# Adjacency count build: two destination halves packed into 16-bit words, with one completion signal per set

A Trainium2 kernel in raw Bass, reviewed for correctness before it was run.

## The reference

~~~python
import numpy as np
import jax
import jax.numpy as jnp
def _softmax(x, axis=-1):
    return jax.nn.softmax(x, axis=axis)
def _gelu(x):
    return jax.nn.gelu(x, approximate=True)
def _silu(x):
    return jax.nn.silu(x)
def _sigmoid(x):
    return jax.nn.sigmoid(x)
def _layernorm(x, axis=-1, eps=1e-05):
    m = jnp.mean(x, axis=axis, keepdims=True)
    v = jnp.var(x, axis=axis, keepdims=True)
    return (x - m) / jnp.sqrt(v + eps)
def _scatter_add(tgt, idx, src, axis=0):
    return tgt.at[idx].add(src)
def _segment_sum(src, seg, n):
    return jax.ops.segment_sum(src, seg, n)
kernel_name = 'mk_gnn_preln_d1_gnn_r8_af5081'
def setup_inputs(seed: int=0):
    np.random.seed(seed)
    _w = jnp.asarray
    def _rec_inputs():
        import jax
        import jax.numpy as jnp
        _gk = jax.random.key(seed)
        x = -0.000202 + 1 * jax.random.normal(jax.random.fold_in(_gk, 1), (12500, 128), jnp.float32)
        src = jax.random.randint(jax.random.fold_in(_gk, 2), (200000,), 0, 12500, jnp.int32)
        dst = jax.random.randint(jax.random.fold_in(_gk, 3), (200000,), 0, 12500, jnp.int32)
        _o = jnp.argsort(dst, stable=True)
        src = src[_o]
        dst = dst[_o]
        return (x, src, dst)
    x, src, dst = _rec_inputs()
    def _L0_gnn_setup():
        import jax, jax.numpy as jnp
        import numpy as np
        N, E, F, H, L = (6250, 75000, 128, 128, 5)
        key = jax.random.key(seed)
        ks = jax.random.split(key, 16)
        s = 1.0 / np.sqrt(H)
        u = lambda k, shape: jax.random.uniform(k, shape, jnp.float32, -s, s)
        return {'x': jax.random.normal(ks[0], (N, F), jnp.float32), 'edge_index': jax.random.randint(ks[1], (2, E), 0, N, jnp.int64), 'enc_w1': u(ks[2], (H, F)), 'enc_b1': u(ks[3], (H,)), 'enc_w2': u(ks[4], (H, H)), 'enc_b2': u(ks[5], (H,)), 'conv_w': u(ks[6], (L, H, H)), 'gru_wih': u(ks[7], (3 * H, H)), 'gru_whh': u(ks[8], (3 * H, H)), 'gru_bih': u(ks[9], (3 * H,)), 'gru_bhh': u(ks[10], (3 * H,)), 'dec_w1': u(ks[11], (H, H)), 'dec_b1': u(ks[12], (H,)), 'dec_w2': u(ks[13], (F, H)), 'dec_b2': u(ks[14], (F,))}
    _L0_gnn_all = _L0_gnn_setup()
    _L0_gnn_in = {k: v for k, v in _L0_gnn_all.items() if k in ('enc_w1', 'enc_b1', 'enc_w2', 'enc_b2', 'conv_w', 'gru_wih', 'gru_whh', 'gru_bih', 'gru_bhh', 'dec_w1', 'dec_b1', 'dec_w2', 'dec_b2')}
    del _L0_gnn_all
    return {'x': x, 'src': src, 'dst': dst, 'L0_gnn_enc_w1': _L0_gnn_in['enc_w1'], 'L0_gnn_enc_b1': _L0_gnn_in['enc_b1'], 'L0_gnn_enc_w2': _L0_gnn_in['enc_w2'], 'L0_gnn_enc_b2': _L0_gnn_in['enc_b2'], 'L0_gnn_conv_w': _L0_gnn_in['conv_w'], 'L0_gnn_gru_wih': _L0_gnn_in['gru_wih'], 'L0_gnn_gru_whh': _L0_gnn_in['gru_whh'], 'L0_gnn_gru_bih': _L0_gnn_in['gru_bih'], 'L0_gnn_gru_bhh': _L0_gnn_in['gru_bhh'], 'L0_gnn_dec_w1': _L0_gnn_in['dec_w1'], 'L0_gnn_dec_b1': _L0_gnn_in['dec_b1'], 'L0_gnn_dec_w2': _L0_gnn_in['dec_w2'], 'L0_gnn_dec_b2': _L0_gnn_in['dec_b2']}
def reference(x, src, dst, L0_gnn_enc_w1, L0_gnn_enc_b1, L0_gnn_enc_w2, L0_gnn_enc_b2, L0_gnn_conv_w, L0_gnn_gru_wih, L0_gnn_gru_whh, L0_gnn_gru_bih, L0_gnn_gru_bhh, L0_gnn_dec_w1, L0_gnn_dec_b1, L0_gnn_dec_w2, L0_gnn_dec_b2):
    import jax
    import jax.numpy as jnp
    def _L0_gnn_ref(x, edge_index, enc_w1, enc_b1, enc_w2, enc_b2, conv_w, gru_wih, gru_whh, gru_bih, gru_bhh, dec_w1, dec_b1, dec_w2, dec_b2):
        import jax, jax.numpy as jnp
        import numpy as np
        N, E, F, H, L = (6250, 75000, 128, 128, 5)
        src, dst = (edge_index[0], edge_index[1])
        n_nodes = x.shape[0]
        h = jnp.maximum(x @ enc_w1.T + enc_b1, 0.0) @ enc_w2.T + enc_b2
        def step(h, w):
            m = h @ w
            agg = jax.ops.segment_sum(m[src], dst, num_segments=n_nodes)
            gi = agg @ gru_wih.T + gru_bih
            gh = h @ gru_whh.T + gru_bhh
            ir, iz, i_n = jnp.split(gi, 3, axis=1)
            hr, hz, h_n = jnp.split(gh, 3, axis=1)
            r = jax.nn.sigmoid(ir + hr)
            z = jax.nn.sigmoid(iz + hz)
            n = jnp.tanh(i_n + r * h_n)
            return ((1.0 - z) * n + z * h, None)
        h, _ = jax.lax.scan(step, h, conv_w)
        h = jnp.maximum(h, 0.0)
        out = jnp.maximum(h @ dec_w1.T + dec_b1, 0.0) @ dec_w2.T + dec_b2
        return jax.nn.sigmoid(out)
    edge_index = jnp.stack([src, dst])
    h = jnp.maximum(_layernorm(x, axis=-1), 0.0)
    x = x + _L0_gnn_ref(h, edge_index, L0_gnn_enc_w1, L0_gnn_enc_b1, L0_gnn_enc_w2, L0_gnn_enc_b2, L0_gnn_conv_w, L0_gnn_gru_wih, L0_gnn_gru_whh, L0_gnn_gru_bih, L0_gnn_gru_bhh, L0_gnn_dec_w1, L0_gnn_dec_b1, L0_gnn_dec_w2, L0_gnn_dec_b2)
    return x
_drawn_inputs = setup_inputs
def setup_inputs(seed=0):
    import zlib
    import numpy as np
    out = dict(_drawn_inputs(seed))
    spreads = {}
    factors = {'L0_gnn_enc_w1': 3.444,
     'L0_gnn_enc_b1': 5.835,
     'L0_gnn_enc_w2': 3.867,
     'L0_gnn_enc_b2': 9.198,
     'L0_gnn_conv_w': 4.2,
     'L0_gnn_gru_wih': 2.715,
     'L0_gnn_gru_whh': 21.298,
     'L0_gnn_gru_bih': 200.0,
     'L0_gnn_gru_bhh': 200.0,
     'L0_gnn_dec_b1': 8.0,
     'L0_gnn_dec_b2': 4.985}
    for name, (base, spread) in spreads.items():
        noise = np.random.default_rng([zlib.crc32(name.encode()), seed]).standard_normal(out[name].shape)
        drawn = base * np.exp(spread * noise) if base else spread * noise
        out[name] = jnp.asarray(drawn.astype(out[name].dtype))
    for name, factor in factors.items():
        out[name] = (out[name] * factor).astype(out[name].dtype)
    return out
~~~

## The kernel before

This version passed the check below.

Parts that the change does not touch are left out, as marked.

~~~python
from contextlib import ExitStack
import concourse.bass as bass
from concourse import mybir
P = 128
F32 = mybir.dt.float32
F32R = mybir.dt.float32r
BF16 = mybir.dt.bfloat16
FP16 = mybir.dt.float16
U8 = mybir.dt.uint8
I16 = mybir.dt.int16
I32 = mybir.dt.int32
ALU = mybir.AluOpType
ACT = mybir.ActivationFunctionType
AX_X = mybir.AxisListType.X
N_NODES = 12500
N_EDGES = 200000
LAYERS = 5
H = 128
EPS = 1e-5
X_PARTS = 4
CHUNK = 512
J = CHUNK // P
CHUNKS = -(-N_NODES // CHUNK)
LAST = CHUNKS - 1
LAST_J = -(-(N_NODES - LAST * CHUNK) // P)
NODES_PAD = LAST * CHUNK + LAST_J * P
BLOCKS = NODES_PAD // P
TILES = -(-N_EDGES // P)
GT = 8
GROUPS = -(-TILES // GT)
GROUP_NODES = NODES_PAD // GROUPS
TILE_NODES = GROUP_NODES // GT
MARGIN = 64
ROWS = P
WINDOW = GROUP_NODES + 2 * MARGIN
PLACE = 2 * H
OLD = WINDOW - GROUP_NODES
STEPS = CHUNK // GROUP_NODES
ITER_TILES = STEPS * GT
TAIL_GROUPS = GROUPS - LAST * STEPS
SLOTS = 4
TILE_COLS = CHUNKS * ITER_TILES
GROUP_COLS = CHUNKS * STEPS
SUM_COLS = CHUNK + MARGIN
DENSE_CHUNKS = 13
PAIRS = LAST - DENSE_CHUNKS
EARLY = 12
FIRST_PAIRS = 6
FIRST_STRIPS = (7, 8, 9, 10, 11, 6)
PIECE = 7
PIECES = BLOCKS // PIECE
UNITS = ((0, 4), (4, 7))
FIRST_PORTIONS = ((0, 2, 3, 4, 5, 6, 1), (0, 1, 2, 4, 5, 3, 6))
AHEAD, FRONT = (0, 6), (8, 12)
LIGHT = 7
STEP_PIECES = ((0, 1), (2,), (3, 4), (5, 6), (7, 8), (9,), (10, 11), (12, 13))
PORTIONS = PIECES // 2
PORTION = 2 * PIECE
STRIP_UNITS = PIECES * len(UNITS)
RING_UNITS = 2 * len(UNITS)
SUB = 4
SUBS = DENSE_CHUNKS * CHUNK // SUB
QUARTER = 128
QUARTERS = CHUNK // QUARTER
SET = 4
SET_PAIRS = SET // 2
PAIR_NODES = 2 * SUB
CHUNK_PAIRS = CHUNK // PAIR_NODES
CHUNK_SETS = CHUNK_PAIRS // SET_PAIRS
STEP_SETS = CHUNK_SETS // STEPS
G_LAST = 7
SETS = DENSE_CHUNKS * CHUNK_SETS
BUILD_STEPS = GROUPS - EARLY * STEPS
HOTS = 3
LAYER_STEPS = GROUPS - DENSE_CHUNKS * STEPS
LAYER_PIECES = DENSE_CHUNKS * PIECES
Q_PAIRS = QUARTER // PAIR_NODES
KEYS = BLOCKS * SUB
GRAIN = 16
WIN_ROWS = N_EDGES // GRAIN + 8
FIRST_COLS = -(-TILE_COLS // P)
KEY_BANKS = -(-2 * DENSE_CHUNKS * P // CHUNK)
def cuts(n, parts):
    return [(n * i + parts - 1) // parts for i in range(parts + 1)]
X_AT = cuts(LAST, X_PARTS)
assert GROUP_NODES * GROUPS == NODES_PAD and GROUPS % SLOTS == 0 and STEPS == 2 * SLOTS and TAIL_GROUPS == SLOTS
assert PLACE + WINDOW + ROWS // 2 <= CHUNK
assert MARGIN <= GROUP_NODES and TILE_NODES * GT == GROUP_NODES and LAST - EARLY == EARLY and DENSE_CHUNKS == EARLY + 1
assert PIECE * PIECES == BLOCKS and PIECES % 2 == 0 and KEYS <= CHUNK and KEYS < 2048
assert sorted(sum(STEP_PIECES, ())) == list(range(PIECES)) and LAST % (2 * X_PARTS) == 0
W_ENC1, W_ENC2, W_IH, W_HH, W_DEC1, W_DEC2, W_CONV = 0, 1, 2, 5, 8, 9, 10
W_BLOCKS = W_CONV + LAYERS
B_ENC1, B_ENC2, B_IH, B_HH, B_DEC1 = 0, 1, 2, 5, 8
B_COLS = 9
R, Z, N = 0, 1, 2
DUMP_ROWS = P
G_STEPS = 11
N_LOADS = 4
N_EDGE_LOADS = 4
N_CONSTS = 14
N_FLAGS = 5
def tiles_of(c, s):
    return min(GT, TILES - (c * STEPS + s) * GT) if isinstance(c, int) else GT
def sets_to(step):
    return min(SETS, -(-SETS * (step + 1) // (BUILD_STEPS - 3)))
def in_stages(*stages, between=None):
    for number in range(CHUNKS + len(stages) - 1):
        for s in reversed(range(len(stages))):
            chunk = number - s
            if stages[s] and 0 <= chunk <= LAST:
                stages[s](chunk, LAST_J if chunk == LAST else J)
        if between:
            between(number)
def wait(engine, semaphore, value):
    if not isinstance(value, int) or value > 0:
        engine.wait_ge(semaphore, value)
class Stage:
    def __init__(self, number):
        self.number = number
        self.layer = max(0, number - 1)
        self.building, self.first_strips = number == 0, number == 1
        self.c0 = EARLY if self.building else 0 if self.first_strips else DENSE_CHUNKS
        first = (0, 0) if self.first_strips else (self.c0 - 1, STEPS - 1)
        end = (FIRST_PAIRS, 0) if self.first_strips else (LAST, TAIL_GROUPS - 1)
        self.n_strips = 0 if self.building else FIRST_PAIRS if self.first_strips else DENSE_CHUNKS
        self.groups = [divmod(g, STEPS) for g in range(first[0] * STEPS + first[1], end[0] * STEPS + end[1] + 1)]
        self.halves = 2 * (end[0] + 1) - (2 * first[0] + first[1] // SLOTS)
        self.staged = end[0] + 1 - first[0]
        self.moves = FIRST_PAIRS + 1 if self.first_strips else LAST - self.c0
# ... lines 130 to 148 left out
    def pieces_at(self, step):
        before = AHEAD[min(1, self.layer - 1)] if step < 0 else self.pieces_to(step - 1)
        return [divmod(m, PIECES) for m in range(before, self.pieces_to(step))]
    def strip_end(self, i):
        return next(t for t in range(-1, LAYER_STEPS) if self.pieces_to(t) >= (i + 1) * PIECES)
# ... lines 154 to 189 left out
def gnn(nc, x, src, dst, dst_next, firsts, group_firsts, dst_rows, windows, weights, biases, dec_b2, out):
    table = [nc.dram_tensor(f"table{i}", (NODES_PAD, 2 * H), F32, kind="Internal").ap() for i in range(2)]
    states = nc.dram_tensor("states", (CHUNKS, P, CHUNK), F32, kind="Internal").ap()
    adjacency = nc.dram_tensor("adjacency", (4 * DENSE_CHUNKS, P, BLOCKS * QUARTER), U8, kind="Internal").ap()
    sums = nc.dram_tensor("sums", (NODES_PAD + DUMP_ROWS, H), F32, kind="Internal").ap()
# ... lines 195 to 201 left out
    with ctx:
        def sb(name, shape, dt=F32):
            return ctx.enter_context(nc.sbuf_tensor(name, shape, dt))
        def ps(name):
            return ctx.enter_context(nc.psum_tensor(name, [P, CHUNK], F32))
        def sem(name):
            return ctx.enter_context(nc.semaphore(name))
# ... lines 209 to 243 left out
        room = early_room.enter_context(nc.sbuf_tensor("room", [P, ROOM], F32))
# ... lines 245 to 250 left out
        taken = [0]
        def carve(elements, dt=F32, size=4):
            at = taken[0]
            taken[0] += (elements * size + 3) // 4
# ... lines 255 to 327 left out
        four_ps = ctx.enter_context(nc.psum_tensor("four_ps", [P, 4 * CHUNK], F32))
# ... lines 329 to 381 left out
        hot = sem("hot")
        built = sem("built")
        counts_out = sem("counts_out")
        counts_stored = [sem("counts_stored0"), sem("counts_stored1")]
        raw_loaded = [sem("raw_loaded0"), sem("raw_loaded1")]
        expanded = sem("expanded")
        unit_used = sem("unit_used")
        parts_loaded = [sem(f"parts_loaded{i}") for i in range(PORTIONS)]
        strip_out = sem("strip_out")
        relu_ready = sem("relu_ready")
        dec1_done = sem("dec1_done")
# ... lines 393 to 422 left out
        def _(sp):
            for to, of in ((dst_i, dst), (first_i, firsts), (group_firsts_i, group_firsts), (dst_next_all, dst_next)):
                sp.dma_start(to, of).then_inc(edges_loaded, 16)
            for i in range(X_PARTS):
                a, e = X_AT[i] * J, (X_AT[i + 1] * J if i < X_PARTS - 1 else BLOCKS)
# ... lines 428 to 463 left out
                sp.dma_start(h_old[buffer][:, 0:j * P], states[c, :, 0:j * P]).then_inc(h_loaded[buffer], 16)
            def new_state(layer, v, n, c, j):
                if layer < LAYERS - 1:
                    store_state(c, j, gru, 5 * v + 5)
                else:
                    load_x(n, c, j)
            def new_table(layer, v, n, c, j):
                if layer < LAYERS - 1:
                    store_table((layer + 1) % 2, v + CHUNKS, c, j)
                else:
                    store_out(n, c, j)
            def store_quarter(q):
                sp.wait_ge(counts_out, (q + 1) * Q_PAIRS)
                sp.dma_start(adjacency[q, :, :], quarter_counts[:, q % 2, :]).then_inc(counts_stored[q % 2], 16)
            def load_piece(k, i, p):
                wait(sp, expanded, (i + k.strips) * STRIP_UNITS + (p - 2) * len(UNITS) + len(UNITS))
                turn(i)
                at = k.piece(i, p) * PIECE * QUARTER
                rows = adjacency.rearrange("(i q) p e -> i p q e", q=4)[k.strip_chunk(i), :, :, at:at + PIECE * QUARTER]
                sp.dma_start(raw[:, p % 2, :, :], rows).then_inc(raw_loaded[p % 2], 16)
            def load_portion(layer, portion, stored):
                sp.wait_ge(table_stored, 16 * (CHUNKS * layer + stored + 1))
                a = portion * PORTION
                sp.dma_start(parts[:, a:a + PORTION, :, :].rearrange("p k i f -> p k (i f)").bitcast(F32),
                             table[layer % 2][a * P:(a + PORTION) * P, :].rearrange("(k p) f -> p k f", p=P)).then_inc(parts_loaded[portion], 16)
            def last_chunk_of(portion):
                return min(LAST, ((portion + 1) * PORTION - 1) // J)
            def building(k):
                sp.wait_ge(state_stored, 16 * CHUNKS)
                sp.wait_ge(keys_out, KEY_BANKS)
                for portion in range(QUARTERS + 1):
                    load_portion(0, portion, LAST)
                load_old(EARLY, J, 0, None)
                for step in range(BUILD_STEPS):
                    i, s = divmod(step, STEPS)
                    v = i + (k.v - 1)
                    for quarter in range(QUARTERS * DENSE_CHUNKS):
                        if sets_to(step - 1) < (quarter + 1) * Q_PAIRS // SET_PAIRS <= sets_to(step):
                            store_quarter(quarter)
                    if s == 3 and i > 0:
                        new_state(0, v, None, i + (EARLY - 1), J)
                        load_old(i + EARLY, LAST_J if i + EARLY == LAST else J, 0, v)
                    if s == 5 and i > 0:
                        new_table(0, v, None, i + (EARLY - 1), J)
                new_table(0, k.v + EARLY - 1, None, LAST - 1, J)
                for u in range(2):
                    sp.wait_ge(counts_stored[u], 16 * QUARTERS // 2 * DENSE_CHUNKS)
                for p in range(2):
                    load_piece(Stage(1), 0, p)
                for portion in range(QUARTERS + 1, PORTIONS):
# ... lines 514 to 568 left out
            def layers(k):
# ... lines 570 to 572 left out
                def load_after(i, p):
                    i, p = divmod(i * PIECES + p + 2, PIECES)
                    if i < DENSE_CHUNKS:
                        load_piece(k, i, p)
# ... lines 577 to 714 left out
        def _(act):
            for to, of in ((src_i, src), (w[:, :], weights), (b[:, :], biases), (b2_row, dec_b2)):
                act.dma_start(to, of).then_inc(loaded, 16)
            act.wait_ge(ln_var, 1)
            nc.scalar.activation(ln_b, ln_b, ACT.Sqrt).then_inc(ln_std, 1)
# ... lines 720 to 738 left out
            def first_table(c, j):
                act.wait_ge(table_sum, c + 1)
                wait(act, first_tables_stored[c % 2], c // 2 * 16)
                nc.scalar.activation(first_halves[c % 2][:, 0:j, 0, :], by_tile(table_ps, j), ACT.Copy).then_inc(table_hi, 1)
            in_stages(take_transposes, take_first, take_second, first_table)
            for i in range(KEY_BANKS):
                act.wait_ge(keys_turned, i + 1)
                n = min(CHUNK, 2 * SUBS - i * CHUNK)
                nc.scalar.activation(edge_keys[:, i * CHUNK:i * CHUNK + n], key_ps[i % 2][:, 0:n], ACT.Copy).then_inc(keys_out, 1)
            def gates(v, j):
                n = j * P
# ... lines 750 to 758 left out
            def make_table(v, j, rows=table_ps):
                act.wait_ge(table_sum, v + (CHUNKS + 1))
                act.wait_ge(table_stored, 16 * (v + CHUNKS))
                nc.scalar.activation(by_half[:, 0:j, 0, :], by_tile(rows, j), ACT.Copy).then_inc(table_hi, 1)
            def relu_state(v, n, j):
                act.wait_ge(gru, 5 * v + 5)
                wait(act, dec1_done, n)
                nc.scalar.activation(relu_h[:, 0:j * P], h_new[:, 0:j * P], ACT.Relu).then_inc(relu_ready, 1)
            def relu_first(n, j):
                act.wait_ge(dec1_done, n + 1)
                wait(act, dec2_done, n)
                nc.scalar.activation(decT[:, 0:j * P], table_ps[:, 0:j * P], ACT.Relu, bias=b[:, B_DEC1:B_DEC1 + 1]).then_inc(decT_ready, 1)
            def sigmoid_out(n, j):
                act.wait_ge(dec_biased, n + 1)
                nc.scalar.activation(out_stage[:, 0:j * P], out_stage[:, 0:j * P], ACT.Sigmoid).then_inc(dec_sig, 1)
            def count_edges(q):
                quarter = q // Q_PAIRS
                u = quarter % 2
                if q % Q_PAIRS == 0 and quarter > 1:
                    act.wait_ge(counts_stored[u], 16 * (quarter // 2))
                act.wait_ge(built, q + 1)
                at = q % Q_PAIRS * PAIR_NODES
                to = quarter_counts[:, u, :].rearrange("p (k d) -> p k d", d=QUARTER)[:, :, at:at + PAIR_NODES]
                of = four_banks[:, q % 2 * 2:q % 2 * 2 + 2, 0:KEYS]
                nc.scalar.activation(to.rearrange("p k (b d) -> p b k d", d=SUB), of.rearrange("p b (k d) -> p b k d", d=SUB),
                                     ACT.Copy).then_inc(counts_out, 1)
            def building(k):
                for step in range(BUILD_STEPS):
                    i, s = divmod(step, STEPS)
                    v = i + (k.v - 1)
                    if i > 0 and s == 3:
                        candidate(v, J)
                    for q in range(sets_to(step - 1) * SET_PAIRS, sets_to(step) * SET_PAIRS):
                        count_edges(q)
                    if i > 0 and s == 1:
                        gates(v, J)
                    if i > 0 and s == 4:
                        make_table(v, J, r_ps)
                make_table(k.v + EARLY - 1, J, r_ps)
            def expand(k, i, p):
                for u, (a, e) in enumerate(UNITS):
                    unit = k.unit(i, p, u)
                    act.wait_ge(raw_loaded[p % 2], k.pieces_loaded(i, p))
                    wait(act, unit_used, unit - (RING_UNITS - 1))
                    of = raw[:, p % 2, :, a * QUARTER:e * QUARTER].rearrange("p q (k d) -> p k q d", d=QUARTER)
                    to = counts[:, p % 2, a:e, :].rearrange("p k (q d) -> p k q d", d=QUARTER)
                    nc.scalar.activation(to, of, ACT.Copy).then_inc(expanded, 1)
            def strip_done(k, i):
                act.wait_ge(unit_used, (i + k.strips + 1) * STRIP_UNITS)
                nc.scalar.activation(strip_sum[:, :], strip_ps[:, :], ACT.Copy).then_inc(strip_out, 1)
            def chunk_step(layer, t, v, n, j):
                last_layer = layer == LAYERS - 1
                if t == 1:
                    gates(v, j)
                if t == 2:
                    candidate(v, j)
                if t == 3 and last_layer:
                    relu_state(v, n, j)
                if t == 4:
                    (relu_first(n, j) if last_layer else make_table(v, j))
                if t == 6 and last_layer:
                    sigmoid_out(n, j)
# ... lines 821 to 898 left out
        def _(dve):
# ... lines 900 to 940 left out
            done(ops.tensor_scalar(ln_b, ln_b, 1.0 / H, EPS, ALU.mult, ALU.add))
            ops.scalar_tensor_tensor(out=ln_b, in0=ln_a, scalar=0.25, in1=ln_b, op0=ALU.mult, op1=ALU.add).then_inc(ln_var, 1)
            dve.wait_ge(ln_std, 1)
            done(ops.reciprocal(rstd, ln_b))
            def normalize(c, j):
                wait(dve, transposed, c)
                for t in range(j):
                    at = c * J + t
                    one = bass.ds(at, 1)
                    last = ops.tensor_scalar(x_norm[:, t * H:(t + 1) * H], x_rows[:, bass.ds(at * H, H)],
                                             mean[:, one], rstd[:, one], ALU.subtract, ALU.mult)
                last.then_inc(normed, 1)
            def first_low_halves(c, j):
                dve.wait_ge(table_hi, c + 1)
# ... lines 955 to 1029 left out
            def select(k, c, s):
# ... lines 1031 to 1033 left out
                ops.tensor_tensor(selection[:, s % 2, 0:n, :], on_each(cols_ps[s % 2].bitcast(BF16), n),
                                  along(dst_stage[:, at:at + n], ROWS), ALU.is_equal).then_inc(selected, 1)
            def select_next(k, c, s, end):
                if s + 1 < STEPS:
# ... lines 1038 to 1046 left out
            def combine(k, c, s):
                g = c * STEPS + (k.group + s)
                wait(dve, placed, g)
                ops.tensor_scalar(place[:, :], numbers[:, :], place_cols[:, bass.ds(c * STEPS + s, 1)], None, ALU.is_equal)
                dve.wait_ge(summed, g + 1)
                ops.tensor_reduce(rows[:, :], agg_ps[s % 2][:, 0:2 * H].rearrange("p (i f) -> p f i", i=2), AX_X, ALU.add).then_inc(combined, 1)
# ... lines 1053 to 1096 left out
            def before_candidate(v, j, hn=hn_ps, i_n=r_ps):
# ... lines 1098 to 1101 left out
                ops.scalar_tensor_tensor(out=pre_n[:, 0:n], in0=hn[:, 0:n], scalar=b[:, B_HH + N:B_HH + N + 1],
                                         in1=gate_r[:, 0:n], op0=ALU.add, op1=ALU.mult).then_inc(gru, 1)
                dve.wait_ge(gru, 5 * v + 1)
                dve.wait_ge(gates_ps, 4 * v + 4)
                ops.tensor_tensor(pre_n[:, 0:n], pre_n[:, 0:n], i_n[:, 0:n], ALU.add).then_inc(gru, 1)
            def after_candidate(layer, v, n, j, h):
                to = j * P
                dve.wait_ge(cand, v + 1)
                if layer == LAYERS - 1:
                    wait(dve, dec2_done, n)
                ops.tensor_tensor(diff[:, 0:to], h[:, 0:to], gate_n[:, 0:to], ALU.subtract).then_inc(gru, 1)
                dve.wait_ge(gru, 5 * v + 3)
                dve.wait_ge(gates_rz, 2 * v + 2)
                ops.tensor_tensor(diff[:, 0:to], diff[:, 0:to], gate_z[:, 0:to], ALU.mult).then_inc(gru, 1)
                dve.wait_ge(gru, 5 * v + 4)
                if layer < LAYERS - 1:
                    dve.wait_ge(table_sum, v + CHUNKS)
                    dve.wait_ge(state_stored, 16 * (v + CHUNKS))
                else:
                    dve.wait_ge(state_stored, 16 * CHUNKS * LAYERS)
                    dve.wait_ge(table_sum, CHUNKS * LAYERS)
                    wait(dve, relu_ready, n)
                ops.tensor_tensor(h_new[:, 0:to], diff[:, 0:to], gate_n[:, 0:to], ALU.add).then_inc(gru, 1)
            def add_bias(n, j):
                dve.wait_ge(dec2_done, n + 1)
                dve.wait_ge(table_stored, 16 * CHUNKS * LAYERS)
                wait(dve, out_stored, 16 * n)
                ops.tensor_tensor(by_tile(out_stage, j), by_tile(dec_ps, j), on_each(b2_all[:, :], j), ALU.add).then_inc(dec_biased, 1)
            def add_x(n, j):
                dve.wait_ge(dec_sig, n + 1)
                dve.wait_ge(x_again, 16 * (n + 1))
                ops.tensor_tensor(out_stage[:, 0:j * P], out_stage[:, 0:j * P], x_stage[:, 0:j * P], ALU.add).then_inc(out_ready, 1)
            def one_hots(m):
                wait(dve, built, (m - HOTS + 1) * SET_PAIRS)
                for t in range(SET):
                    at = m * SET + t
                    ops.tensor_scalar(key_hot[m % HOTS][:, t, :], key_cols, edge_keys[:, at:at + 1], None, ALU.is_equal)
                    last = ops.tensor_scalar(low_hot[m % HOTS][:, t, :], key_cols[:, 0:P], edge_keys[:, SUBS + at:SUBS + at + 1], None, ALU.is_equal)
                last.then_inc(hot, 1)
            def building(k):
                c0 = k.c0
                dve.wait_ge(keys_out, KEY_BANKS)
                for cols in cols_ps:
                    ops.tensor_copy(cols, numbers[:, 0:ROWS].bitcast(F32)).then_inc(cols_there, 1)
                dve.wait_ge(cols_there, len(cols_ps))
                stage_src(c0 - 1, 1)
                stage_src(c0, 0)
                stage(k, c0 - 1)
                select(k, c0 - 1, STEPS - 1)
# ... lines 1151 to 1153 left out
                for step in range(BUILD_STEPS):
                    i, s = divmod(step, STEPS)
                    c = i + c0
                    v = i + (k.v - 1)
                    a, e = min(SETS, sets_to(step - 1) + 1), min(SETS, sets_to(step) + 1)
                    middle = a + (e - a + 1) // 2
                    for m in range(a, middle):
# ... lines 1161 to 1254 left out
            def general():
                def one_tile(layer, t):
# ... lines 1257 to 1262 left out
                    dve.wait_ge(g_step[layer], g + 1)
                    ops.tensor_scalar(tile_diag, identity[:, :], tile_dst, None, ALU.mult).then_inc(g_step[layer], 1)
                    dve.wait_ge(g_product[layer], 2 * t + 1)
                    ops.tensor_scalar(tile_equal, agg_ps[0][:, 0:P], tile_dst, None, ALU.is_equal).then_inc(g_step[layer], 1)
                    dve.wait_ge(g_gathered[layer], 16 * (t + 1))
                    ops.tensor_tensor(tile_messages, tile_halves[:, 0:H], tile_halves[:, H:2 * H], ALU.add).then_inc(g_step[layer], 1)
                    dve.wait_ge(g_step[layer], g + 4)
                    ops.tensor_tensor(tile_before, tile_equal, lower, ALU.mult).then_inc(g_step[layer], 1)
                    dve.wait_ge(g_step[layer], g + 5)
                    ops.tensor_reduce(tile_dup, tile_before, AX_X, ALU.add).then_inc(g_step[layer], 1)
# ... lines 1273 to 1275 left out
                    dve.wait_ge(g_step[layer], g + 8)
                    ops.tensor_tensor(tile_row, tile_row, tile_dup, ALU.mult).then_inc(g_step[layer], 1)
                    dve.wait_ge(g_step[layer], g + 9)
                    ops.tensor_tensor(tile_index, tile_row, tile_dst, ALU.add).then_inc(g_step[layer], 1)
# ... lines 1280 to 1305 left out
        def _(pe):
            mm = nc.tensor.matmul
            pe.wait_ge(consts, N_CONSTS)
            for i in range(FIRST_COLS):
                pe.wait_ge(hot_limits, i + 1)
                for d in range(DENSE_CHUNKS):
                    last = mm(agg_ps[0][:, d:d + 1], before_limit[i % 2][:, d * P:(d + 1) * P], ones_bf[:, :],
                              start=(i == 0 and d == 0), stop=(i == FIRST_COLS - 1 and d == DENSE_CHUNKS - 1), skip_group_check=True)
                last.then_inc(limit_sum, 1)
            pe.wait_ge(loaded, 16 * N_LOADS)
            mm(dec_ps[:, 0:H], ones_all[0:1, :], b2_row, start=True, stop=True).then_inc(b2_sum, 1)
            def rows_of(target, lhs, weight, j):
                for t in range(j):
                    last = mm(target[:, t * H:(t + 1) * H], lhs[:, t * P:(t + 1) * P], weight, start=True, stop=True)
                return last
            def transposes(c, j):
                pe.wait_ge(normed, c + 1)
                wait(pe, xT_ready, c)
                for t in range(j):
                    last = nc.tensor.transpose(tr_ps[:, t * P:(t + 1) * P], x_norm[:, t * H:(t + 1) * H], identity[:, :])
                last.then_inc(transposed, 1)
            def first_product(c, j):
                n = j * P
                pe.wait_ge(xT_ready, c + 1)
                wait(pe, encT_ready, c)
                mm(enc1_ps[:, 0:n], wblock(W_ENC1), xT[:, 0:n], start=True, stop=True).then_inc(enc1_done, 1)
            def second_product(c, j):
                n = j * P
                pe.wait_ge(encT_ready, c + 1)
                wait(pe, h0_ready, c)
                mm(enc2_ps[:, 0:n], wblock(W_ENC2), encT[:, 0:n], start=True, stop=True).then_inc(enc2_done, 1)
            def first_table(c, j):
                pe.wait_ge(h0_ready, c + 1)
# ... lines 1339 to 1342 left out
            for i in range(N_FLAGS):
                last = mm(agg_ps[1][0:1, 0:1], flags[:, i:i + 1], ones_all[:, 0:1], start=(i == 0), stop=(i == N_FLAGS - 1))
            last.then_inc(flags_sum, 1)
            for i in range(KEY_BANKS):
                wait(pe, keys_out, i - 1)
                for t in range(min(J, 2 * DENSE_CHUNKS - i * J)):
                    at = i * J + t
                    of = t_key if at < DENSE_CHUNKS else t_low
                    at %= DENSE_CHUNKS
                    last = nc.tensor.transpose(key_ps[i % 2][:, t * P:(t + 1) * P], of[:, at * P:(at + 1) * P], identity[:, :])
                last.then_inc(keys_turned, 1)
            def sum_group(k, c, s):
                g = c * STEPS + (k.group + s)
# ... lines 1356 to 1360 left out
                for t in range(n_tiles):
                    last = mm(agg_ps[s % 2][:, 0:2 * H], selection[:, s % 2, t, :], messages[:, slot, t, :, :].rearrange("p i f -> p (i f)"),
                              start=(t == 0), stop=(t == n_tiles - 1), skip_group_check=True)
                last.then_inc(summed, 1)
            def place_group(k, c, s):
                pe.wait_ge(combined, c * STEPS + (k.group + s + 1))
                mm(placed_ps[s % 2], rows[:, :], place[:, :], start=True, stop=True, skip_group_check=True).then_inc(placed, 1)
            def gates(v, j, a, complete, h, h_ready):
                n = j * P
                pe.wait_ge(*h_ready)
                wait(pe, gates_rz, 2 * v)
                wait(pe, cand, v)
                for gate, bank in ((R, r_ps), (Z, z_ps)):
                    mm(bank[:, 0:n], wblock(W_HH + gate), h[:, 0:n], start=True, stop=False)
                pe.wait_ge(*complete)
                for gate, bank in ((R, r_ps), (Z, z_ps)):
                    mm(bank[:, 0:n], wblock(W_IH + gate), a[:, 0:n], start=False, stop=True).then_inc(gates_ps, 1)
                mm(hn_ps[:, 0:n], wblock(W_HH + N), h[:, 0:n], start=True, stop=True).then_inc(gates_ps, 1)
            def gate_n_input(v, j, a):
                n = j * P
                pe.wait_ge(gates_rz, 2 * v + 1)
                mm(r_ps[:, 0:n], wblock(W_IH + N), a[:, 0:n], start=True, stop=True).then_inc(gates_ps, 1)
            def early_gates(v, a, complete, h, h_ready):
                pe.wait_ge(*h_ready)
                wait(pe, gates_rz, 2 * v)
                wait(pe, cand, v)
                pe.wait_ge(table_out, v + CHUNKS)
                for gate, bank in ((R, r_ps), (Z, z_ps)):
                    mm(bank[:, :], wblock(W_HH + gate), h[:, :], start=True, stop=False)
                pe.wait_ge(*complete)
                for gate, bank in ((R, r_ps), (Z, z_ps)):
                    mm(bank[:, :], wblock(W_IH + gate), a[:, :], start=False, stop=True).then_inc(gates_ps, 1)
            def early_candidate(v, a, h):
                pe.wait_ge(gates_rz, 2 * v + 1)
                mm(r_ps[:, :], wblock(W_HH + N), h[:, :], start=True, stop=True).then_inc(gates_ps, 1)
                pe.wait_ge(gates_rz, 2 * v + 2)
                mm(z_ps[:, :], wblock(W_IH + N), a[:, :], start=True, stop=True).then_inc(gates_ps, 1)
            def make_table(layer, v, j, rows=table_ps):
                pe.wait_ge(gru, 5 * v + 5)
                pe.wait_ge(table_out, v + CHUNKS)
                rows_of(rows, h_new, wblock(W_CONV + layer + 1), j).then_inc(table_sum, 1)
            def decode_first(n, j):
                pe.wait_ge(relu_ready, n + 1)
                wait(pe, decT_ready, n)
                mm(table_ps[:, 0:j * P], wblock(W_DEC1), relu_h[:, 0:j * P], start=True, stop=True).then_inc(dec1_done, 1)
            def decode_second(n, j):
                pe.wait_ge(decT_ready, n + 1)
                wait(pe, dec_biased, n)
                rows_of(dec_ps, decT, wblock(W_DEC2), j).then_inc(dec2_done, 1)
            def build_counts(m):
                pe.wait_ge(hot, m + 1)
                for t in range(SET):
                    if t % 2 == 0:
                        wait(pe, counts_out, m * SET_PAIRS + t // 2 - 1)
                    last = mm(four_banks[:, t, 0:KEYS], low_hot[m % HOTS][:, t, :], key_hot[m % HOTS][:, t, :], start=True, stop=True)
                    if t % 2 == 1:
                        last.then_inc(built, 1)
            def building(k):
                sum_group(k, k.c0 - 1, STEPS - 1)
                for step in range(BUILD_STEPS):
                    i, s = divmod(step, STEPS)
                    v = i + (k.v - 1)
                    sum_group(k, i + k.c0, s)
                    if step == 0:
                        place_group(k, k.c0 - 1, STEPS - 1)
                    if i > 0 and s == 2:
                        early_candidate(v, chunk_sum, h_old[0])
                    for m in range(sets_to(step - 1), sets_to(step)):
                        build_counts(m)
                    if i > 0 and s == 1:
                        early_gates(v, chunk_sum, (chunk_moved, i * 2 + 2 * k.moved), h_old[0], (h_loaded[0], i * 16 + 16 * k.old[0]))
                    if i > 0 and s == 4:
                        make_table(0, v, J, r_ps)
                    place_group(k, i + k.c0, s)
                make_table(0, k.v + EARLY - 1, J, r_ps)
            def sum_piece(k, i, p):
                at_first = isinstance(i, int) and i == 0
                for u, (a, e) in enumerate(UNITS):
                    if at_first and p % 2 == 0 and u == 0:
                        pe.wait_ge(parts_loaded[k.piece(i, p) // 2], 16 * (k.layer + 1))
                    if k.first_strips and at_first and p == 0 and u == 0:
                        pe.wait_ge(counts_out, DENSE_CHUNKS * CHUNK_PAIRS)
                    if p == 0 and u == 0:
                        wait(pe, strip_out, i + k.strips)
                    pe.wait_ge(expanded, k.unit(i, p, u) + 1)
                    for at in range(a, e):
                        block = k.piece(i, p) * PIECE + at
                        for half in range(2):
                            last = mm(strip_ps, parts[:, block, half, :], counts[:, p % 2, at, :],
                                      start=(p == 0 and at == 0 and half == 0), stop=(p == PIECES - 1 and at == PIECE - 1 and half == 1))
                    last.then_inc(unit_used, 1)
            def chunk_step(k, t, kind, d, v, n):
                last_layer = k.layer == LAYERS - 1
                a = (strip_sum, chunk_sum)[kind]
                if t == 1:
                    complete = ((strip_out, d + (k.strips + 1)), (chunk_moved, d * 2 + 2 * (k.move0 + k.c0 + 1)))[kind]
                    gates(v, J, a, complete, h_old[kind], (h_loaded[kind], k.old_loaded(d, kind)))
                if t == 2:
# ... lines 1459 to 1544 left out
            def general():
                def one_tile(layer, t):
                    pe.wait_ge(g_step[layer], G_STEPS * t + 2)
                    mm(agg_ps[0][:, 0:P], ones_all[:, :], tile_diag, start=True, stop=True).then_inc(g_product[layer], 1)
                    pe.wait_ge(g_step[layer], G_STEPS * t + 4)
                    mm(agg_ps[1][:, 0:H], tile_equal, tile_messages, start=True, stop=True).then_inc(g_product[layer], 1)
                def one_chunk(layer, c, j):
                    v = layer * CHUNKS + c
                    pe.wait_ge(g_rows, 16 * (v + 1))
                    wait(pe, g_agg, v)
                    for t in range(j):
                        last = nc.tensor.transpose(agg_ps[0][:, t * P:(t + 1) * P], sum_rows[:, t * H:(t + 1) * H], identity[:, :])
                    last.then_inc(g_turned, 1)
                    gates(v, j, chunk_sum, (g_agg, v + 1), h_old[0], (h_loaded[0], 16 * (v + 1)))
                    gate_n_input(v, j, chunk_sum)
# ... lines 1560 to 1573 left out
BUILD_ROOM = (PORTIONS - 2) * PORTION * 2 * H
ROOM = (BLOCKS * 2 * H + 2 * PIECE * CHUNK + 2 * PIECE * CHUNK // 4 + SLOTS * GT * 2 * H + 2 * GT * ROWS)
def kernel(x, src, dst, L0_gnn_enc_w1, L0_gnn_enc_b1, L0_gnn_enc_w2, L0_gnn_enc_b2, L0_gnn_conv_w, L0_gnn_gru_wih,
# ... lines 1577 to 1612 left out
    aps = [nc.dram_tensor(f"in_{k}", a.shape, mybir.dt.from_np(a.dtype), kind="ExternalInput").ap() for k, a in arrays.items()]
    out = nc.dram_tensor("out", (NODES_PAD, H), F32, kind="ExternalOutput").ap()
# ... lines 1615 to 1618 left out
~~~

## The change

The build phase now counts two groups of destination nodes in one PSUM bank. The one-hot of the second group is scaled by 256, so one fp32 word holds both counts and ScalarE evacuates them as a uint16 whose two bytes are the two uint8 counts. Each set of four matmuls then needs one ScalarE copy of half the elements instead of two copies, and one signal in each direction. The interleaved column order this leaves in the adjacency table is undone for free when the strip sums are copied out of PSUM.

~~~diff
--- before.py
+++ after.py
@@ -6,8 +6,9 @@
 F32R = mybir.dt.float32r
 BF16 = mybir.dt.bfloat16
 FP16 = mybir.dt.float16
 U8 = mybir.dt.uint8
+U16 = mybir.dt.uint16
 I16 = mybir.dt.int16
 I32 = mybir.dt.int32
 ALU = mybir.AluOpType
 ACT = mybir.ActivationFunctionType
@@ -63,8 +64,9 @@
 QUARTER = 128
 QUARTERS = CHUNK // QUARTER
 SET = 4
 SET_PAIRS = SET // 2
+HALF = QUARTER // 2
 PAIR_NODES = 2 * SUB
 CHUNK_PAIRS = CHUNK // PAIR_NODES
 CHUNK_SETS = CHUNK_PAIRS // SET_PAIRS
 STEP_SETS = CHUNK_SETS // STEPS
@@ -73,9 +75,9 @@
 BUILD_STEPS = GROUPS - EARLY * STEPS
 HOTS = 3
 LAYER_STEPS = GROUPS - DENSE_CHUNKS * STEPS
 LAYER_PIECES = DENSE_CHUNKS * PIECES
-Q_PAIRS = QUARTER // PAIR_NODES
+Q_SETS = QUARTER // PAIR_NODES // SET_PAIRS
 KEYS = BLOCKS * SUB
 GRAIN = 16
 WIN_ROWS = N_EDGES // GRAIN + 8
 FIRST_COLS = -(-TILE_COLS // P)
@@ -113,8 +115,11 @@
             between(number)
 def wait(engine, semaphore, value):
     if not isinstance(value, int) or value > 0:
         engine.wait_ge(semaphore, value)
+def sub_of(m, t):
+    quarter, j = divmod(m * SET_PAIRS + t // 2, QUARTER // PAIR_NODES)
+    return quarter * (QUARTER // SUB) + (t % 2) * (HALF // SUB) + j
 class Stage:
     def __init__(self, number):
         self.number = number
         self.layer = max(0, number - 1)
@@ -472,9 +477,9 @@
                     store_table((layer + 1) % 2, v + CHUNKS, c, j)
                 else:
                     store_out(n, c, j)
             def store_quarter(q):
-                sp.wait_ge(counts_out, (q + 1) * Q_PAIRS)
+                sp.wait_ge(counts_out, (q + 1) * Q_SETS)
                 sp.dma_start(adjacency[q, :, :], quarter_counts[:, q % 2, :]).then_inc(counts_stored[q % 2], 16)
             def load_piece(k, i, p):
                 wait(sp, expanded, (i + k.strips) * STRIP_UNITS + (p - 2) * len(UNITS) + len(UNITS))
                 turn(i)
@@ -497,9 +502,9 @@
                 for step in range(BUILD_STEPS):
                     i, s = divmod(step, STEPS)
                     v = i + (k.v - 1)
                     for quarter in range(QUARTERS * DENSE_CHUNKS):
-                        if sets_to(step - 1) < (quarter + 1) * Q_PAIRS // SET_PAIRS <= sets_to(step):
+                        if sets_to(step - 1) < (quarter + 1) * Q_SETS <= sets_to(step):
                             store_quarter(quarter)
                     if s == 3 and i > 0:
                         new_state(0, v, None, i + (EARLY - 1), J)
                         load_old(i + EARLY, LAST_J if i + EARLY == LAST else J, 0, v)
@@ -770,27 +775,28 @@
                 nc.scalar.activation(decT[:, 0:j * P], table_ps[:, 0:j * P], ACT.Relu, bias=b[:, B_DEC1:B_DEC1 + 1]).then_inc(decT_ready, 1)
             def sigmoid_out(n, j):
                 act.wait_ge(dec_biased, n + 1)
                 nc.scalar.activation(out_stage[:, 0:j * P], out_stage[:, 0:j * P], ACT.Sigmoid).then_inc(dec_sig, 1)
-            def count_edges(q):
-                quarter = q // Q_PAIRS
+            def count_edges(m):
+                quarter = m // Q_SETS
                 u = quarter % 2
-                if q % Q_PAIRS == 0 and quarter > 1:
+                if m % Q_SETS == 0 and quarter > 1:
                     act.wait_ge(counts_stored[u], 16 * (quarter // 2))
-                act.wait_ge(built, q + 1)
-                at = q % Q_PAIRS * PAIR_NODES
-                to = quarter_counts[:, u, :].rearrange("p (k d) -> p k d", d=QUARTER)[:, :, at:at + PAIR_NODES]
-                of = four_banks[:, q % 2 * 2:q % 2 * 2 + 2, 0:KEYS]
+                act.wait_ge(built, m + 1)
+                n = SET_PAIRS * SUB
+                at = m % Q_SETS * n
+                to = quarter_counts[:, u, :].bitcast(U16).rearrange("p (k d) -> p k d", d=HALF)[:, :, at:at + n]
+                of = four_banks[:, m % 2 * SET_PAIRS:(m % 2 + 1) * SET_PAIRS, 0:KEYS]
                 nc.scalar.activation(to.rearrange("p k (b d) -> p b k d", d=SUB), of.rearrange("p b (k d) -> p b k d", d=SUB),
                                      ACT.Copy).then_inc(counts_out, 1)
             def building(k):
                 for step in range(BUILD_STEPS):
                     i, s = divmod(step, STEPS)
                     v = i + (k.v - 1)
                     if i > 0 and s == 3:
                         candidate(v, J)
-                    for q in range(sets_to(step - 1) * SET_PAIRS, sets_to(step) * SET_PAIRS):
-                        count_edges(q)
+                    for m in range(sets_to(step - 1), sets_to(step)):
+                        count_edges(m)
                     if i > 0 and s == 1:
                         gates(v, J)
                     if i > 0 and s == 4:
                         make_table(v, J, r_ps)
@@ -804,9 +810,10 @@
                     to = counts[:, p % 2, a:e, :].rearrange("p k (q d) -> p k q d", d=QUARTER)
                     nc.scalar.activation(to, of, ACT.Copy).then_inc(expanded, 1)
             def strip_done(k, i):
                 act.wait_ge(unit_used, (i + k.strips + 1) * STRIP_UNITS)
-                nc.scalar.activation(strip_sum[:, :], strip_ps[:, :], ACT.Copy).then_inc(strip_out, 1)
+                nc.scalar.activation(strip_sum[:, :].rearrange("p (q s d) -> p q d s", s=2, d=HALF),
+                                     strip_ps[:, :].rearrange("p (q d s) -> p q d s", s=2, d=HALF), ACT.Copy).then_inc(strip_out, 1)
             def chunk_step(layer, t, v, n, j):
                 last_layer = layer == LAYERS - 1
                 if t == 1:
                     gates(v, j)
@@ -1133,10 +1140,13 @@
                 ops.tensor_tensor(out_stage[:, 0:j * P], out_stage[:, 0:j * P], x_stage[:, 0:j * P], ALU.add).then_inc(out_ready, 1)
             def one_hots(m):
                 wait(dve, built, (m - HOTS + 1) * SET_PAIRS)
                 for t in range(SET):
-                    at = m * SET + t
-                    ops.tensor_scalar(key_hot[m % HOTS][:, t, :], key_cols, edge_keys[:, at:at + 1], None, ALU.is_equal)
+                    at = sub_of(m, t)
+                    if t % 2 == 0:
+                        ops.tensor_scalar(key_hot[m % HOTS][:, t, :], key_cols, edge_keys[:, at:at + 1], None, ALU.is_equal)
+                    else:
+                        ops.tensor_scalar(key_hot[m % HOTS][:, t, :], key_cols, edge_keys[:, at:at + 1], 256.0, ALU.is_equal, ALU.mult)
                     last = ops.tensor_scalar(low_hot[m % HOTS][:, t, :], key_cols[:, 0:P], edge_keys[:, SUBS + at:SUBS + at + 1], None, ALU.is_equal)
                 last.then_inc(hot, 1)
             def building(k):
                 c0 = k.c0
@@ -1408,14 +1418,13 @@
                 wait(pe, dec_biased, n)
                 rows_of(dec_ps, decT, wblock(W_DEC2), j).then_inc(dec2_done, 1)
             def build_counts(m):
                 pe.wait_ge(hot, m + 1)
+                wait(pe, counts_out, m - 1)
                 for t in range(SET):
-                    if t % 2 == 0:
-                        wait(pe, counts_out, m * SET_PAIRS + t // 2 - 1)
-                    last = mm(four_banks[:, t, 0:KEYS], low_hot[m % HOTS][:, t, :], key_hot[m % HOTS][:, t, :], start=True, stop=True)
-                    if t % 2 == 1:
-                        last.then_inc(built, 1)
+                    bank = m % 2 * SET_PAIRS + t // 2
+                    last = mm(four_banks[:, bank, 0:KEYS], low_hot[m % HOTS][:, t, :], key_hot[m % HOTS][:, t, :], start=(t % 2 == 0), stop=(t % 2 == 1))
+                last.then_inc(built, 1)
             def building(k):
                 sum_group(k, k.c0 - 1, STEPS - 1)
                 for step in range(BUILD_STEPS):
                     i, s = divmod(step, STEPS)
@@ -1438,9 +1447,9 @@
                 for u, (a, e) in enumerate(UNITS):
                     if at_first and p % 2 == 0 and u == 0:
                         pe.wait_ge(parts_loaded[k.piece(i, p) // 2], 16 * (k.layer + 1))
                     if k.first_strips and at_first and p == 0 and u == 0:
-                        pe.wait_ge(counts_out, DENSE_CHUNKS * CHUNK_PAIRS)
+                        pe.wait_ge(counts_out, SETS)
                     if p == 0 and u == 0:
                         wait(pe, strip_out, i + k.strips)
                     pe.wait_ge(expanded, k.unit(i, p, u) + 1)
                     for at in range(a, e):
~~~

## The check

The check is the build for the chip, then a run in the instruction-level simulator with its race detector on. The run must end, and the outputs must be finite and agree with the reference within bounds. The ways it can end:

A. it passes
B. a data race: two accesses to the same memory (SBUF, PSUM or DRAM) that nothing orders, a PSUM bank conflict among them
C. a semaphore race: a wait that different increments can meet, or an increment or clear that is not ordered with a wait and can change what the wait sees
D. deadlock or hang: instructions wait on each other for ever, whether the build finds the cycle, the simulator stops, or the run times out
E. NaN or inf turns up in an output or on the way
F. wrong values: finite, but they differ from the reference by more than the check allows
G. a read of memory that was never written or still holds another tile's data, or an access out of bounds
H. the build refuses the kernel: no space, an operand or instruction that the hardware rules do not allow, or a check of the builder such as low-precision accumulation
I. the chip stops the program with an error

## The review, before the run

**Sizes.** `CHUNKS` is 25, `BLOCKS` 98, `KEYS` 392 and `STEPS` 8. `CHUNK_SETS` is 32, `SETS` 416 and `Q_SETS` 8. `SET_PAIRS` stays 2 and `HOTS` is 3. `BUILD_STEPS` is 100, so `sets_to(0)` = ceil(416/97) = 5.

**`built` (PE increments; ACT and DVE wait).** This is the least trusted place. The old `build_counts` incremented on every odd `t`, two per set. The new one has a single `last.then_inc(built, 1)` after the loop, one per set and 416 in total.
- ACT follows: `act.wait_ge(built, m + 1)`.
- DVE does not. `one_hots` still has `wait(dve, built, (m - HOTS + 1) * SET_PAIRS)`, which is 2(m − 2).

The DVE wait guards reuse of `key_hot[m % HOTS]` and `low_hot[m % HOTS]`, so it should require sets 0..m−3, which is m − 2 in the new unit. Trip by trip:
- m = 0, 1, 2: no wait.
- m = 3: `built` ≥ 2, sets 0 and 1. This is stricter than needed but can be met.
- m = 4: `built` ≥ 4, sets 0 to 3. `hot` is already 4, so it can be met.
- m = 5: `built` ≥ 6, sets 0 to 5. Set 5 begins with `pe.wait_ge(hot, m + 1)`, which is `hot` ≥ 6, and only `one_hots(5)` supplies that.

PE can bring `built` to 5 at most while DVE waits for 6, so DVE and PE wait on each other. DVE runs one set ahead: in step 0, `a` = 1 and `e` = 6, so m = 5 falls in the first step. ACT and SP stall behind them. The last trip, m = 415, would ask for 826 out of a possible 416, so no timing saves it. No shown line increments `built` elsewhere. The old `act.wait_ge(built, q + 1)` also relied on exactly one increment per pair.

**`counts_out` (ACT increments; PE and SP wait).** The unit moved to one per set, and its waits agree.
- PE waits `m - 1`: set m reuses the banks of set m − 2, which is counted at m − 1.
- `store_quarter` waits `(q + 1) * Q_SETS`, at most 52 × 8 = 416.
- The first strip waits `SETS` = 416.

**PSUM banks.** Set m uses banks `m % 2 * SET_PAIRS + t // 2`, and ACT reads the same two. PE writes the other pair meanwhile, so there is no collision. In each bank the even `t` starts and the odd `t` stops, one group at a time. The Trainium skill's PSUM page says the starting matmul clears its bank's written bits, and no second group is open there.

**`quarter_counts`.** It alternates by quarter. Reuse waits on `counts_stored[u]` at 16 × (quarter // 2), tested when `m % Q_SETS == 0`. This is safe.

**Layout.** `sub_of` gives quarter × 32 + (t % 2) × 16 + j, so odd `t` holds nodes 64 higher. The uint16 at word d holds node d in its low byte and node 64 + d in its high byte. `strip_done` reads `(q d s)` and writes `(q s d)`, which restores node order. The bitcast gives 98 × 64 words, matching the 98 blocks of `KEYS`. Both ACT patterns are [P, 2, 98, 4].

**Numerics.** 256 is a power of two, exact in bf16 or fp16; the declaration of `key_hot` is not shown. The largest packed value is 65535, exact in fp32 and in range for uint16. A low count of 256 would carry into the high byte, but uint8 could not hold it before either.

**Build rules.** A pointer scalar with an immediate second operand is ordinary for `tensor_scalar`. The narrow ACT write goes to SBUF. `Q_PAIRS` is removed, and all its shown uses are replaced.

**Earlier failures.** DVE's waits up to m = 4 are at least as strict as before, so a race is unlikely to be reported first. The first quarter store needs 8 sets and is never reached.

The fix is `wait(dve, built, m - HOTS + 1)`.

Chances: A 2%, B 1%, C 1%, D 92%, E 0.5%, F 1.5%, G 0.5%, H 1%, I 0.5%.

Forecast: D

## The result

The version deadlocked.

~~~text
DeadlockException: Deadlock detected!
simulate(): machine quiescent with 28 timeline(s) still parked — deadlock:
  core 0 I-15450: parked on SemWait { wait: SyncWait { sync_type: semaphore, id: 162, ant_name: Some("built"), wait_mode: sem_ge_imm, wait_value: Some(6), wait_reg: None }, receive_overhead_ns: 7 }
  core 0 I-15451: parked on DeviceAcquire { device: Engine { engine: DVE, component: WAIT_STAGE }, role: OTHER, parts: DeviceParts { mask: 65535, mode: 0 } }
  core 0 I-15452: parked on DeviceAcquire { device: Engine { engine: DVE, component: WAIT_STAGE }, role: OTHER, parts: DeviceParts { mask: 65535, mode: 0 } }
  core 0 I-15453: parked on DeviceAcquire { device: Engine { engine: DVE, component: WAIT_STAGE }, role: OTHER, parts: DeviceParts { mask: 65535, mode: 0 } }
  core 0 I-15454: parked on DeviceAcquire { device: Engine { engine: DVE, component: WAIT_STAGE }, role: OTHER, parts: DeviceParts { mask: 65535, mode: 0 } }
  core 0 I-15455: parked on DeviceAcquire { device: Engine { engine: DVE, component: WAIT_STAGE }, role: OTHER, parts: DeviceParts { mask: 65535, mode: 0 } }
  core 0 I-15456: parked on DeviceAcquire { device: Engine { engine: DVE, component: WAIT_STAGE }, role: OTHER, parts: DeviceParts { mask: 65535, mode: 0 } }
  core 0 I-15457: parked on DeviceAcquire { device: Engine { engine: DVE, component: WAIT_STAGE }, role: OTHER, parts: DeviceParts { mask: 65535, mode: 0 } }
  core 0 I-15459: parked on DeviceAcquire { device: Engine { engine: DVE, component: WAIT_STAGE }, role: OTHER, parts: DeviceParts { mask: 65535, mode: 0 } }
  core 0 I-15463: parked on DeviceAcquire { device: Engine { engine: DVE, component: ISSUE_QUEUE }, role: OTHER, parts: DeviceParts { mask: 65535, mode: 0 } }
  core 0 I-28655: parked on SemWait { wait: SyncWait { sync_type: semaphore, id: 161, ant_name: Some("hot"), wait_mode: sem_ge_imm, wait_value: Some(6), wait_reg: None }, receive_overhead_ns: 12 }
  core 0 I-3572: parked on SemWait { wait: SyncWait { sync_type: semaphore, id: 145, ant_name: Some("summed"), wait_mode: sem_ge_imm, wait_value: Some(4), wait_reg: None }, receive_overhead_ns: 8 }
  core 0 I-490: parked on SemWait { wait: SyncWait { sync_type: semaphore, id: 163, ant_name: Some("counts_out"), wait_mode: sem_ge_imm, wait_value: Some(8), wait_reg: None }, receive_overhead_ns: 0 }
  core 0 I-6328: parked on SemWait { wait: SyncWait { sync_type: semaphore, id: 162, ant_name: Some("built"), wait_mode: sem_ge_imm, wait_value: Some(6), wait_reg: None }, receive_overhead_ns: 8 }
~~~

## The repair

A later version passed the same check. Against the failing version:

~~~diff
--- before.py
+++ after.py
@@ -1133,19 +1133,19 @@
                 dve.wait_ge(dec2_done, n + 1)
                 dve.wait_ge(table_stored, 16 * CHUNKS * LAYERS)
                 wait(dve, out_stored, 16 * n)
                 ops.tensor_tensor(by_tile(out_stage, j), by_tile(dec_ps, j), on_each(b2_all[:, :], j), ALU.add).then_inc(dec_biased, 1)
             def add_x(n, j):
                 dve.wait_ge(dec_sig, n + 1)
                 dve.wait_ge(x_again, 16 * (n + 1))
                 ops.tensor_tensor(out_stage[:, 0:j * P], out_stage[:, 0:j * P], x_stage[:, 0:j * P], ALU.add).then_inc(out_ready, 1)
             def one_hots(m):
-                wait(dve, built, (m - HOTS + 1) * SET_PAIRS)
+                wait(dve, built, m - HOTS + 1)
                 for t in range(SET):
                     at = sub_of(m, t)
                     if t % 2 == 0:
                         ops.tensor_scalar(key_hot[m % HOTS][:, t, :], key_cols, edge_keys[:, at:at + 1], None, ALU.is_equal)
                     else:
                         ops.tensor_scalar(key_hot[m % HOTS][:, t, :], key_cols, edge_keys[:, at:at + 1], 256.0, ALU.is_equal, ALU.mult)
                     last = ops.tensor_scalar(low_hot[m % HOTS][:, t, :], key_cols[:, 0:P], edge_keys[:, SUBS + at:SUBS + at + 1], None, ALU.is_equal)
                 last.then_inc(hot, 1)
             def building(k):
~~~

## Why

**The fault.** The change moved `built` to a new unit and left one waiter in the old one. Before it, `build_counts` ran `last.then_inc(built, 1)` on every odd `t`, so each set raised `built` by two. After it, the increment stands once behind the loop, so each set raises it by one. ACT follows with `act.wait_ge(built, m + 1)`. DVE does not: `one_hots` still begins with `wait(dve, built, (m - HOTS + 1) * SET_PAIRS)`, which is 2(m − 2).

That wait guards reuse of `key_hot[m % HOTS]` and `low_hot[m % HOTS]`. Set m may overwrite a slot once set m − 3 has been read, which means m − 2 finished sets.

**Why m = 5 is first.** Before `one_hots(m)` signals, `hot` is at most m, so PE can have finished only sets 0 to m − 1 and `built` is at most m. The wait can be met while 2(m − 2) ≤ m, that is up to m = 4. At m = 5 it asks for 6 and at most 5 can exist.

**The cycle, in code order.**
- DVE, in `one_hots(5)`: the wait for `built` ≥ 6 comes first. `last.then_inc(hot, 1)`, the sixth increment of `hot`, comes last.
- PE, in `build_counts(5)`: `pe.wait_ge(hot, m + 1)`, here `hot` ≥ 6, comes first. `last.then_inc(built, 1)`, the sixth increment of `built`, comes last.

DVE waits for an increment that stands behind PE's wait, and PE waits for one that stands behind DVE's.

**The message.**
- I-28655 waits for `hot` at 6, and PE's is the only shown wait on `hot`.
- Two instructions wait for `built` at 6. Both shown waits give 6 at m = 5, DVE's as 2 × 3 and ACT's as m + 1. I-15450 is taken to be DVE's, because the next numbers are held at DVE's wait stage. That leaves I-6328 for ACT.
- I-490 waits for `counts_out` at 8. That is SP's `store_quarter(0)`, (0 + 1) × 8. `sets_to(0)` is 5 and `sets_to(1)` is 9, so it belongs to step 1. ACT has counted sets 0 to 4 only.
- I-3572 waits for `summed` at 4. PE runs one `sum_group` before the loop, one in step 0 and one in step 1, then meets `build_counts(5)` in step 1. `summed` therefore stops at 3.

I-6328, I-490 and I-3572 are victims; in the code shown they hold nothing that DVE or PE needs to break the cycle.

**The repair.** Its only changed line is `wait(dve, built, m - HOTS + 1)`. At m = 5 it asks for 3, which sets 0 to 2 supply. It cures the fault and does not merely silence the check. PE issues its sets in order, so `built` ≥ m − 2 still says that set m − 3 has been read before its slot is written again. That is the guarantee the old count gave with two increments per set.

The repaired version passed with everything else in the change as it was. So the packing by 256, the uint16 copy, the order from `sub_of`, the un-interleaving in `strip_done`, the bank choice and the new `counts_out` counts are not at fault under this check.

**Not settled.** The engine that waits in I-3572 is not shown. DVE's `combine` is the only shown wait on `summed`, but DVE is taken to be held at `built`, so the waiter is probably in lines left out. The exact place of `one_hots(5)` among DVE's other work in step 0 is also left out. The counts above do not depend on it.

## On a chip

The same hang would be expected on a chip, ending in an execution timeout, because no timing can supply the sixth increment of either semaphore. This rests on the code's counts and on the Trainium skill's page "Debugging Trainium Hangs", which gives unsatisfiable semaphore waits as a usual cause of a kernel hang; the chip itself was not run.

## The review in hindsight

The review was right in both letter and cause. The deciding step was to list every waiter on `built` after finding that its increment had changed from two per set to one: "ACT follows", then "DVE does not". It then tried m = 3, 4 and 5 with numbers and found the first trip that cannot be met. The tool printed the same two values, `built` at 6 and `hot` at 6. The fix it proposed is the line of the repair.

One sentence is loose. "The first quarter store needs 8 sets and is never reached" holds for the transfer but not for its wait. SP reaches `sp.wait_ge(counts_out, (q + 1) * Q_SETS)` and is parked there, as I-490 shows. The review had already said that SP stalls, so nothing in the forecast turned on it.

## What to carry to other kernels

When a change alters how often a semaphore is incremented, list every wait on it, on every engine, and restate each in the new unit. A wait that guards buffer reuse on the producer's side is easily left behind: here lines just below it in `one_hots` were edited and the wait was not. For each wait, compare its value with the most increments that can exist before the waiter's own next signal. Work several trips, since the first ones may carry no wait or an over-strict one that can still be met, as m = 0 to 4 did here.
